# adaLN block: chunked linear attention, FIR branches, gating, routed experts

A Trainium2 kernel in raw Bass, and a series of changes to it. Each change is traced through the code, then its result is given.

The block runs in stages, each with its own buffers and a `Block` in which the engines run their own programs and meet only through semaphores. `stage_front` turns the input into keys, queries and values in 16 chunks of 32 tokens and carries a recurrent state; `stage_back` mixes the FIR and attention branches, adds the residual in `ps_o`, and normalises the result; `stage_experts` gathers rows, runs each expert and scatters the weighted output back. In `stage_back` the loop is skewed: at step i the engines handle unit t = i, m = i - 1, n = i - 2 and l = i - 3. Several buffers are doubled by the parity of the unit, and `need(eng, sem, n)` waits for count n + 1, or for nothing when n is negative.

## The inputs

The reference program's inputs, by name, type and shape:

~~~text
L0_attn_hidden_states: float32 [16, 512, 128]
L0_attn_Wq: float32 [128, 128]
L0_attn_Wk: float32 [128, 128]
L0_attn_Wv: float32 [128, 128]
L0_attn_Wb: float32 [128, 8]
L0_attn_conv_q_w: float32 [128, 4]
L0_attn_conv_k_w: float32 [128, 4]
L0_attn_conv_v_w: float32 [128, 4]
L0_attn_fir_short_w: float32 [8, 16, 3]
L0_attn_fir_long_w: float32 [8, 16, 31]
L0_attn_floor_W: float32 [128, 8]
L0_attn_floor_b: float32 [8]
L0_attn_fus_W1: float32 [128, 256]
L0_attn_fus_b1: float32 [256]
L0_attn_fus_W2: float32 [256, 32]
L0_attn_fus_b2: float32 [32]
L0_attn_norm_pf_w: float32 [16]
L0_attn_norm_o_w: float32 [16]
L0_attn_Wo: float32 [128, 128]
L0_ffn_router_w1: float32 [128, 128]
L0_ffn_router_w2: float32 [128, 16]
L0_ffn_w1: float32 [16, 128, 256]
L0_ffn_w2: float32 [16, 128, 256]
L0_ffn_w3: float32 [16, 256, 128]
L0_c: float32 [16, 128]
L0_wmod: float32 [128, 768]
~~~

## The kernel

This version passes the check below. Parts that the changes do not touch are left out, as marked.

~~~python
from contextlib import ExitStack
import concourse.bass as bass
from concourse import mybir
FP = mybir.dt.float32
U32 = mybir.dt.uint32
ALU = mybir.AluOpType
ACT = mybir.ActivationFunctionType
AXX = mybir.AxisListType.X
P = 128
NB, S, D = 16, 512, 128
NH, DH = 8, 16
C = 32
NCH = S // C
NJ = S // P
TAPS, FIR_S, FIR_L = 4, 3, 31
NF = 256
NG = 4
E, DFF, CAP, RH = 16, 256, 32, 128
NQ, G2 = 4, 2
NI = NB * G2
BAND = 2 * P - 1
LN_EPS = RMS_EPS = 1e-5
L2_EPS = 1e-6
CMAX = 0.2
SA, CA, GA, SB_, CB, GB = range(6)
K_T, B_T, Q_T, V_T = range(4)
CHG = 8
NCG = D // CHG
def cut(t, start, n):
    return t[:, start:start + n] if isinstance(start, int) else t[:, bass.ds(start, n)]
# ... lines 31 to 56 left out
def landed(eng, sems, t, u, dmas=1):
    eng.wait_ge(sems[u], (t - u + 2) * 8 * dmas)
class Ctx:
    def __init__(self, nc, stack):
        self.nc, self.stack = nc, stack
    def sb(self, name, shape, dt=FP):
        return self.stack.enter_context(self.nc.sbuf_tensor(name, shape, dt))
    def ps(self, name):
        return self.stack.enter_context(self.nc.psum_tensor(name, [P, 512], FP))
    def sem(self, name):
        return self.stack.enter_context(self.nc.semaphore(name))
def stage_setup(nc, g, a):
    DRAWN = 3 + 3 * NQ + NB // 2 - 1
    with ExitStack() as stack:
# ... lines 71 to 89 left out
        SILU_DONE, GATE_ROWS_DONE = 1, 2
        block = stack.enter_context(nc.Block())
        weights = g.weights + [(Wqkv[:, n, :], w) for n, w in enumerate(a.Wqkv)] \
            + [(taps_row[:, n, :], w.rearrange("(u o) k -> u (o k)", u=1).broadcast_to([P, D * TAPS])) for n, w in enumerate(a.taps)] \
            + [(W2[:, :, :], a.fus_W2.rearrange("(m p) n -> p m n", p=P)), (floor_W[:, :], a.floor_W), (Wb[:, :], a.Wb)]
        @block.sync
        def _(sp):
            sp.dma_start(c_in[:, :], a.c).then_inc(c_ready, 16)
            sp.dma_start(wmod[:, :], a.wmod).then_inc(c_ready, 16)
            for dst, src in weights[::2]:
                sp.dma_start(dst, src, allow_slow_non_contiguous=True).then_inc(w_in, 16)
            sp.wait_ge(act_done, GATE_ROWS_DONE)
            sp.dma_start(a.gate_rows.rearrange("k b d -> b k d"), gates_row[:, :, :]).then_inc(rows_moved, 16)
            sp.wait_ge(rows_moved, 16)
            for bp in range(4):
                sp.dma_start(g.gb_rows[32 * bp:32 * bp + 32, :, :, :],
                             a.gate_rows[1].rearrange("(t h e) d -> h t e d", t=2, h=4)[bp:bp + 1]
                             .broadcast_to([32, 2, 2, D])).then_inc(rows_moved, 16)
            sp.wait_ge(band_ready, 2)
            sp.dma_start(a.band, band[:, :]).then_inc(band_out, 16)
            sp.wait_ge(rows_moved, 16 * 5)
            sp.wait_ge(band_out, 16)
            sp.wait_ge(w_in, 16 * len(weights))
        @block.scalar
        def _(act):
            for dst, src in weights[1::2]:
                act.dma_start(dst, src, allow_slow_non_contiguous=True).then_inc(w_in, 16)
            act.wait_ge(c_turned, 1)
            act.activation(c_act[:, :], ps_c[:, 0:NB], ACT.Silu).then_inc(act_done, 1)
            act.wait_ge(row_ready, 1)
            act.activation(gates_row[:, :, :], ps_row[0:NB, 0:2 * D].rearrange("b (k d) -> b k d", k=2),
                           ACT.Copy).then_inc(act_done, 1)
        @block.gpsimd
        def _(pool):
# ... lines 124 to 128 left out
            pool.memset(g.eps_rms[:, :], DH * RMS_EPS ** 2).then_inc(cleared, 1)
            pool.memset(g.eps_ln[:, :], LN_EPS).then_inc(g.constants, 1)
            pool.wait_ge(cleared, 6)
            pool.wait_ge(g.constants, 1)
# ... lines 133 to 154 left out
        def _(pe):
            pe.wait_ge(c_ready, 32)
            pe.wait_ge(drawn, 1)
            pe.transpose(ps_c[:, 0:NB], c_in[:, :], g.ident[0:NB, 0:NB]).then_inc(c_turned, 1)
            pe.wait_ge(act_done, SILU_DONE)
            for n in range(6):
                last = pe.matmul(ps_mod[:, n * NB:(n + 1) * NB], wmod[:, n * D:(n + 1) * D], c_act[:, :],
                                 start=True, stop=True)
            last.then_inc(mod_ready, 1)
            pe.wait_ge(gate_ready, 1)
            for n, which in enumerate((GA, GB)):
                last = pe.transpose(ps_row[0:NB, n * D:(n + 1) * D], g.mod[:, which, :], g.ident[:, :])
            last.then_inc(row_ready, 1)
# ... lines 168 to 211 left out
FIRST = -10
D_K, D_Q, D_KT, D_W, D_KG, D_T, D_A = 3, 6, 6, 5, 5, 4, 4
def need(eng, sem, n, per=1):
    if n >= 0:
        eng.wait_ge(sem, (n + 1) * per)
def unit(n):
    return n if 0 <= n < NCH else None
def stage_front(nc, g, a):
    with ExitStack() as stack:
        k = Ctx(nc, stack)
        W = NB * C
# ... lines 223 to 227 left out
        k_cm = [k.sb(f"f_k_cm{u}", [P, W]) for u in range(D_K)]
        q_cm = [k.sb(f"f_q_cm{u}", [P, W]) for u in range(D_Q)]
        v_pad = [k.sb(f"f_v_pad{u}", [P, NB, FIR_S - 1 + C]) for u in range(2)]
        square = [k.sb(f"f_square{n}", [P, W]) for n in "kq"]
        hid = [k.sb(f"f_hid{m}", [P, W]) for m in range(2)]
        k_tok = [k.sb(f"f_k_tok{u}", [P, W]) for u in range(D_KT)]
        v_tok = [k.sb(f"f_v_tok{u}", [P, W]) for u in range(2)]
        short, s_tok = k.sb("f_short", [P, W]), [k.sb(f"f_s_tok{u}", [P, W]) for u in range(2)]
        sm_tok = [k.sb(f"f_sm_tok{u}", [P, NB, 32]) for u in range(2)]
        sm_half = [k.sb(f"f_sm_half{u}", [P, NB, 16]) for u in range(2)]
        root, inv = k.sb("f_root", [P, NB, G2]), k.sb("f_inv", [P, NB, G2])
        beta, bn, gamma = k.sb("f_beta", [P, NB, G2]), k.sb("f_bn", [P, NB, G2]), k.sb("f_gamma", [P, NB, G2])
        kg_tok, kg_cm = k.sb("f_kg_tok", [P, W]), [k.sb(f"f_kg_cm{u}", [P, W]) for u in range(D_KG)]
        w_tok = [k.sb(f"f_w_tok{u}", [P, W]) for u in range(D_W)]
        heads_k, heads_q = k.sb("f_heads_k", [P, NB, G2, C]), k.sb("f_heads_q", [P, NB, G2, C])
        L = [k.sb(f"f_L{u}", [P, 2, C, C]) for u in range(2)]
        prod = k.sb("f_prod", [P, 2 * 240])
        TT = [k.sb(f"f_TT{u}", [P, NI * C]) for u in range(D_T)]
        attn = [k.sb(f"f_attn{u}", [P, NI, C]) for u in range(D_A)]
        r = k.sb("f_r", [P, W])
        u_wide, u_tok = k.sb("f_u_wide", [P, NB * 64]), k.sb("f_u_tok", [P, W])
        state = [k.sb(f"f_state{u}", [P, W]) for u in range(2)]
        o_wide, o_tok = k.sb("f_o_wide", [P, NB * 64]), [k.sb(f"f_o_tok{u}", [P, W]) for u in range(2)]
        ps_p = [k.ps(f"ps_p{u}") for u in range(2)]
        ps_r, ps_s = k.ps("ps_r"), k.ps("ps_s")
        ps_a, ps_b = (stack.enter_context(nc.psum_tensor(n, [P, 2 * W], FP)) for n in ("ps_a", "ps_b"))
        names = """ln_step ln_var ln_root ln_inv ln_ready xh_ready x_ps h_ready halo_ready
                   k_ps v_ps q_ps f0_ps f1_ps sm_ps silu_k silu_v silu_q square_k square_q gelu_0 gelu_1
                   v_halo k_turned v_turned short_step short_done s_turned sm_turned sm_halved
                   nk_root nk_inv beta_ready pool_step gamma_ready kg_turned kg_ready w_ready heads_ready
                   gl_ps ga_ps L_taken attn_ready L_masked solved TT_ready
                   state_ready r_ps r_ready u_ps u_ready u_copied s_ps o1_ps o_ps o_turned o_copied""".split()
        s = {n: nc.alloc_semaphore(name="f_" + n) for n in names}
        xs_in = [nc.alloc_semaphore(name=f"f_xs_in{u}") for u in range(3)]
        v_out, s_out, sm_out, o_out = ([nc.alloc_semaphore(name=f"f_{n}_out{u}") for u in range(2)] for n in ("v", "s", "sm", "o"))
        own = [*s.values(), *xs_in, *v_out, *s_out, *sm_out, *o_out]
        quad = lambda q: slice(32 * q, 32 * q + 32)
        by_seq = lambda x: x.rearrange("p (b c) -> p b c", b=NB)
        SOLVE = 60
        block = stack.enter_context(nc.Block())
        bank, before, count = {}, {}, []
        for i in range(FIRST, NCH):
            for kind, n in [(x, unit(i + 5)) for x in ("k", "v", "q", "f0", "f1", "sm")] + [("x", unit(i + 9))]:
                if n is not None:
# ... lines 272 to 285 left out
        def _(sp):
            def load_x(n):
                need(sp, s["xh_ready"], n - 3)
                sp.dma_start(x_in[n % 3][:, :, :], a.x[4 * (n % 4):4 * (n % 4) + 4, n // 4 * P:n // 4 * P + P, :]
                             .rearrange("b p d -> p b d")).then_inc(xs_in[n % 3], 16)
            def store(dst, t, src, sems):
                sp.dma_start(dst[t], src).then_inc(sems[t % 2], 16)
            for n in range(3):
                load_x(n)
            for i in range(FIRST, NCH):
                t = unit(i + 5)
                if t is not None:
                    need(sp, s["v_turned"], t)
                    store(a.v_tok, t, v_tok[t % 2][:, :], v_out)
                    need(sp, s["s_turned"], t)
                    store(a.s_tok, t, s_tok[t % 2][:, :], s_out)
                if unit(i) is not None:
                    need(sp, s["o_copied"], i)
                    store(a.o_tok, i, o_tok[i % 2][:, :], o_out)
                m = unit(i + 4)
                if m is not None:
                    need(sp, s["sm_halved"], m)
                    store(a.logits, m, sm_half[m % 2][:, :, :].rearrange("p b r -> p (b r)"), sm_out)
                n = unit(i + 12)
                if n is not None and n >= 3:
                    load_x(n)
            for sems in (v_out, s_out, sm_out, o_out):
                for sem in sems:
                    sp.wait_ge(sem, 16 * NCH // 2)
        @block.gpsimd
        def _(pool):
            pool.memset(state[1][:, :], 0.0).then_inc(s["state_ready"], 1)
            done = 0
            def then(ins):
# ... lines 320 to 357 left out
        def _(act):
# ... lines 359 to 363 left out
            for i in range(FIRST, NCH):
                t = unit(i + 4)
                if t is not None:
                    need(act, s["sm_turned"], t)
                    need(act, s["nk_inv"], t - 1)
                    act.activation(root[:, :, :], sm_tok[t % 2][:, :, 12:14], ACT.Sqrt, bias=g.eps_l2[:, :]).then_inc(s["nk_root"], 1)
                n = unit(i + 9)
                if n is not None:
                    need(act, s["ln_var"], n)
                    need(act, s["ln_ready"], n - 1)
                    act.activation(dev[:, :], mv[:, :, 1], ACT.Sqrt, bias=g.eps_ln[:, :]).then_inc(s["ln_root"], 1)
                if t is not None:
                    need(act, s["gamma_ready"], t - 1)
                    act.activation(beta[:, :, :], sm_tok[t % 2][:, :, 10:12], ACT.Tanh, scale=0.5).then_inc(s["beta_ready"], 1)
                    if t >= 2:
                        act.wait_ge(sm_out[t % 2], 16 * (t // 2))
                    act.activation(sm_half[t % 2][:, :, :], sm_tok[t % 2][:, :, 0:16], ACT.Copy).then_inc(s["sm_halved"], 1)
                t = unit(i + 5)
                if t is not None:
# ... lines 383 to 387 left out
                    need(act, s["sm_ps"], t - 1)
                    act.activation(square[0][:, :], k_cm[t % D_K][:, :], ACT.Square).then_inc(s["square_k"], 1)
                if n is not None:
                    need(act, s["ln_ready"], n)
                    need(act, s["x_ps"], n - 1)
                    for m in range(4):
                        last = act.activation(xh[:, m, :], x_in[n % 3][:, m, :], ACT.Identity, bias=shift[:, m:m + 1], scale=rstd[:, m:m + 1])
                    last.then_inc(s["xh_ready"], 1)
                if t is not None:
                    need(act, s["v_ps"], t)
# ... lines 398 to 401 left out
                if unit(i) is not None:
                    need(act, s["u_ready"], i)
                    need(act, s["o_ps"], i - 1)
                    take_valid(u_tok, u_wide).then_inc(s["u_copied"], 1)
                    need(act, s["s_ps"], i)
                    need(act, s["r_ps"], i - 1)
                    need(act, s["o1_ps"], i - 1)
                    for n2 in range(G2):
                        cols = slice(n2 * DH, (n2 + 1) * DH)
                        last = act.activation(by_seq(state[i % 2][:, :])[:, :, cols], by_seq(ps_s[:, :])[:, :, cols], ACT.Copy,
                                              scale=g.pair_mask[:, n2 * DH:n2 * DH + 1])
                    last.then_inc(s["state_ready"], 1)
                if t is not None:
                    need(act, s["q_ps"], t)
# ... lines 416 to 418 left out
                    need(act, s["sm_ps"], t - 1)
                    act.activation(square[1][:, :], q_cm[t % D_Q][:, :], ACT.Square).then_inc(s["square_q"], 1)
                    for m in range(2):
                        need(act, s[f"f{m}_ps"], t)
                        need(act, s["sm_ps"], t - 1)
                        act.activation(hid[m][:, :], ps_p[bank[f"f{m}", t]][:, :], ACT.Gelu, bias=g.fus_b1[:, m:m + 1]).then_inc(s[f"gelu_{m}"], 1)
                if unit(i) is not None:
                    need(act, s["o_turned"], i)
# ... lines 427 to 450 left out
        def _(pe):
# ... lines 452 to 472 left out
            for i in range(FIRST, NCH):
# ... lines 474 to 511 left out
                if d is not None:
                    need(pe, s["attn_ready"], min(d + 3, NCH - 1))
                    need(pe, s["o_turned"], d - 1)
                    per_pair(double(ps_b), narrow(state[(d - 1) % 2]),
                             lambda b, q: q_cm[d % D_Q][quad(q), b * C:b * C + C].unsqueeze(1).broadcast_to([32, G2, C]), in_bank, stop=False)\
                        .then_inc(s["o1_ps"], 1)
                    need(pe, s["u_copied"], d)
                    per_pair(double(ps_b), narrow(u_tok), lambda b, q: attn[d % D_A][quad(q), 2 * b:2 * b + 2, :].rearrange("p g c -> p (g c)"), never)\
                        .then_inc(s["o_ps"], 1)
                if t is not None:
                    ps = free_bank(pe, "sm", t)
# ... lines 523 to 531 left out
                if n is not None:
                    ps = free_bank(pe, "x", n)
                    need(pe, s["xh_ready"], n)
                    for m in range(4):
                        last = pe.transpose(ps[:, m * P:(m + 1) * P], xh[:, m, :], g.ident[:, :])
                    last.then_inc(s["x_ps"], 1)
        @block.vector
        def _(dve):
            def solve(p, first, last):
                M = L[p % 2]
                for m in range(first, last):
# ... lines 543 to 548 left out
                    dve.tensor_tensor(tmp, M[:, :, m + 1:, m:m + 1].broadcast_to([P, 2, rows, cols]),
                                      M[:, :, m:m + 1, 0:cols].broadcast_to([P, 2, rows, cols]), ALU.mult).then_inc(s["solved"], 1)
                    need(dve, s["solved"], at)
                    dve.tensor_tensor(M[:, :, m + 1:, 0:cols], M[:, :, m + 1:, 0:cols], tmp, ALU.add).then_inc(s["solved"], 1)
            by_head = lambda x: x[:, :].rearrange("p (n d) -> p n d", d=DH)
            wide = lambda x: x[:, :, :].rearrange("p b g -> p (b g)").unsqueeze(2).broadcast_to([P, NI, DH])
            for i in range(FIRST, NCH):
# ... lines 556 to 560 left out
                if d is not None:
                    need(dve, s["r_ps"], d)
                    need(dve, s["w_ready"], d)
                    need(dve, s["u_ps"], d - 1)
                    dve.tensor_tensor(r[:, :], ps_r[:, :], w_tok[d % D_W][:, :], ALU.subtract).then_inc(s["r_ready"], 1)
                if t4 is not None:
                    need(dve, s["nk_root"], t4)
                    need(dve, s["gamma_ready"], t4 - 1)
                    dve.reciprocal(inv[:, :, :], root[:, :, :]).then_inc(s["nk_inv"], 1)
                if n is not None:
                    need(dve, s["ln_root"], n)
                    need(dve, s["xh_ready"], n - 1)
                    dve.reciprocal(rstd[:, :], dev[:, :]).then_inc(s["ln_inv"], 1)
                    need(dve, s["ln_inv"], n)
                    dve.scalar_tensor_tensor(shift[:, :], mv[:, :, 0], -1.0, rstd[:, :], ALU.mult, ALU.mult).then_inc(s["ln_ready"], 1)
                if t3 is not None:
                    need(dve, s["gl_ps"], t3)
# ... lines 578 to 581 left out
                    dve.tensor_tensor(attn[t3 % D_A][:, :, :], ps_b[:, :].rearrange("p (n i) -> p n i", i=C),
                                      g.causal[:, :].unsqueeze(1).broadcast_to([P, NI, C]), ALU.mult).then_inc(s["attn_ready"], 1)
                part(0, 4)
                if d is not None:
                    need(dve, s["u_ps"], d)
                    need(dve, s["s_ps"], d - 1)
                    need(dve, s["u_copied"], d - 1)
                    dve.transpose(u_wide[:, :], ps_a[:, :]).then_inc(s["u_ready"], 1)
                if t4 is not None:
                    need(dve, s["gamma_ready"], t4)
                    need(dve, s["kg_ready"], t4 - 1)
                    dve.tensor_tensor(by_head(kg_tok), by_head(k_tok[t4 % D_KT]), wide(gamma), ALU.mult).then_inc(s["kg_turned"], 1)
                    need(dve, s["r_ready"], t4 - D_W)
                    dve.tensor_tensor(by_head(w_tok[t4 % D_W]), by_head(v_tok[t4 % 2]), wide(bn), ALU.mult).then_inc(s["w_ready"], 1)
                    need(dve, s["kg_turned"], t4)
                    need(dve, s["r_ps"], t4 - D_KG)
                    need(dve, s["heads_ready"], t4 - D_KG)
                    dve.transpose(kg_cm[t4 % D_KG][:, :], kg_tok[:, :]).then_inc(s["kg_ready"], 1)
                part(4, 9)
                if t is not None:
# ... lines 602 to 609 left out
                if d is not None:
                    need(dve, s["o_ps"], d)
                    need(dve, s["o_copied"], d - 1)
                    dve.transpose(o_wide[:, :], ps_b[:, :]).then_inc(s["o_turned"], 1)
                if t is not None:
                    need(dve, s["v_halo"], t)
# ... lines 616 to 623 left out
                    if t >= 2:
                        dve.wait_ge(s_out[t % 2], 16 * (t // 2))
                    dve.transpose(s_tok[t % 2][:, :], short[:, :]).then_inc(s["s_turned"], 1)
                part(9, 13)
                if n1 is not None:
# ... lines 629 to 631 left out
                    for m in range(4):
                        dve.bn_stats(st[:, m, :], x_in[n1 % 3][:, m, :]).then_inc(s["ln_step"], 1)
                    need(dve, s["ln_step"], 4 * n1 + 3)
                    for m in range(4):
# ... lines 636 to 644 left out
                if i % 2 == 1:
                    for m in (i + 1, i + 2):
                        if unit(m) is not None:
                            need(dve, s["solved"], (m // 2 + 1) * SOLVE - 1)
                            need(dve, s["u_ps"], m - D_T)
                            dve.transpose(TT[m % D_T][:, :].rearrange("p (n i) -> p i n", i=C), L[m // 2 % 2][:, m % 2, :, :]).then_inc(s["TT_ready"], 1)
    nc.clear_and_free_semaphores(own)
    with nc.Block():
        pass
def stage_back(nc, g, a):
    with ExitStack() as stack:
        k = Ctx(nc, stack)
        W = NB * C
# ... lines 658 to 660 left out
        y_all = [k.sb(f"b_y{u}", [P, 4, NB, C]) for u in range(2)]
        gate = [k.sb(f"b_gate{u}", [P, 4 * NI, NG]) for u in range(3)]
        floor = k.sb("b_floor", [P, 4 * NI])
        top, nq = k.sb("b_top", [P, 4 * NI]), k.sb("b_nq", [P, 4 * NI])
        minus_half = k.sb("b_minus_half", [P, 4])
        ga_rows, WoB = k.sb("b_ga_rows", [P, NB, D]), k.sb("b_WoB", [P, NB, D])
        rb = k.sb("b_rb", [NB, RH])
        acc, sq = [k.sb(f"b_acc{u}", [P, W]) for u in range(2)], k.sb("b_sq", [P, W])
        by_v, by_o = k.sb("b_by_v", [P, W]), k.sb("b_by_o", [P, W])
        sums, factor = k.sb("b_sums", [P, NI]), k.sb("b_factor", [P, NI])
        normed, nT = k.sb("b_normed", [P, W]), [k.sb(f"b_nT{u}", [P, W]) for u in range(2)]
        x1, xh = ([k.sb(f"b_{n}{u}", [P, 4, D]) for u in range(2)] for n in ("x1", "xh"))
        st, mv = k.sb("b_st", [P, 4, 6]), k.sb("b_mv", [P, 4, 2])
        rstd, shift = k.sb("b_rstd", [P, 4]), k.sb("b_shift", [P, 4])
        hT, rh, lg = [k.sb(f"b_hT{u}", [P, W]) for u in range(2)], k.sb("b_rh", [P, W]), [k.sb(f"b_lg{u}", [E, W]) for u in range(2)]
        ps_y = [k.ps(f"b_ps_y{u}") for u in range(2)]
        ps_o = [k.ps(f"b_ps_o{u}") for u in range(2)]
        ps_t, ps_r1, ps_r2 = k.ps("b_ps_t"), k.ps("b_ps_r1"), k.ps("b_ps_r2")
        names = """fir_ready WoB_ready rb_ps rb_ready y_ps y_ready gate_step shifted gates_exp q_root factor_root exponent eps_added gates_ready
                   prod_step add_step acc_ready sq_ready sums_step sums_ready factor_ready normed_ready nT_ready
                   x_ps o_ps x1_ready st_ready var_ready rstd_ready shift_ready xh_ready
                   t_ps hT_ready r1_ps rh_ready r2_ps lg_ready""".split()
        s = {n: k.sem("b_" + n) for n in names}
        w_in, ga_in = k.sem("b_w_in"), k.sem("b_ga_in")
        sm_q, v_q = [k.sem(f"b_sm_q{u}") for u in range(4)], [k.sem(f"b_v_q{u}") for u in range(4)]
        so_in, xs_in = [k.sem(f"b_so_in{u}") for u in range(3)], [k.sem(f"b_xs_in{u}") for u in range(3)]
        x1_out, xh_out, lg_out = ([k.sem(f"b_{n}_out{u}") for u in range(2)] for n in ("x1", "xh", "lg"))
        quad = lambda q: slice(32 * q, 32 * q + 32)
        heads = lambda x: x[:, :].rearrange("p (n d) -> p n d", d=DH)
        seqs = lambda x: x[:, :].rearrange("p (b c) -> p b c", c=C)
        LAST = NCH + 3
        block = stack.enter_context(nc.Block())
        def gate_of(n, t):
            return gate[t // 4 % 3][:, t % 4 * NI:(t % 4 + 1) * NI, n:n + 1].broadcast_to([P, NI, DH])
        @block.sync
        def _(sp):
# ... lines 697 to 699 left out
            def load_unit(t):
                need(sp, s["prod_step"], 3 * (t - 3) + 2)
                sp.dma_start(s_in[t % 3][:, :], a.s_tok[t]).then_inc(so_in[t % 3], 16)
                sp.dma_start(o_in[t % 3][:, :], a.o_tok[t]).then_inc(so_in[t % 3], 16)
                need(sp, s["x_ps"], t - 3)
                for b in range(4):
# ... lines 706 to 711 left out
            load_unit(1)
            sp.dma_start(ga_rows[:, :, :], a.gate_rows[0:1].broadcast_to([P, NB, D])).then_inc(ga_in, 16)
            load_unit(2)
            load_quarter(2)
            load_quarter(3)
            for i in range(LAST):
# ... lines 718 to 720 left out
                if t is not None:
                    need(sp, s["x1_ready"], t)
                    for b in range(4):
                        sp.dma_start(a.rows(a.out, t, b), x1[t % 2][quad(b), :, :]).then_inc(x1_out[t % 2], 16)
                    need(sp, s["xh_ready"], t)
                    for b in range(4):
# ... lines 727 to 736 left out
        def _(pool):
            done = 0
            def inverse_root(out, src, eps, sem):
                nonlocal done
                done += 1
                pool.tensor_scalar(out, src, eps, None, ALU.add).then_inc(s["eps_added"], 1)
                pool.wait_ge(s["eps_added"], done)
                pool.tensor_tensor(out, out, minus_half[:, :], ALU.pow).then_inc(sem, 1)
            pool.memset(minus_half[:, :], -0.5).then_inc(s["exponent"], 1)
            pool.wait_ge(s["exponent"], 1)
            for i in range(LAST):
                m = unit(i - 1)
                if m is not None:
                    need(pool, s["var_ready"], m)
                    need(pool, s["xh_ready"], m - 1)
                    inverse_root(rstd[:, :], mv[:, :, 1], LN_EPS, s["rstd_ready"])
        @block.scalar
        def _(act):
            def gate_functions(j):
                z, zf = gate[j % 3], floor
                act.wait_ge(sm_q[j], 16)
                need(act, s["gates_ready"], j - 1)
                act.activation(nq[:, :].rearrange("p (n g) -> p n g", g=G2), sm_all[:, 4 * j:4 * j + 4, :, 14:16].rearrange("p t b g -> p (t b) g"),
                               ACT.Sqrt, bias=g.eps_l2[:, :]).then_inc(s["q_root"], 1)
                need(act, s["shifted"], j)
                act.activation(z[:, :, 3], z[:, :, 3], ACT.Tanh, scale=0.5)
                act.activation(zf[:, :], zf[:, :], ACT.Tanh, scale=0.5)
                act.activation(z[:, :, 0:3], z[:, :, 0:3], ACT.Exp).then_inc(s["gates_exp"], 1)
            act.wait_ge(w_in, 64)
            act.activation(fir[:, :, :, :], window[:, :, :, ::-1], ACT.Copy).then_inc(s["fir_ready"], 1)
            gate_functions(0)
            act.wait_ge(s["rb_ps"], 1)
            act.activation(rb[:, :], ps_r1[0:NB, 0:RH], ACT.Copy).then_inc(s["rb_ready"], 1)
            gate_functions(1)
            for i in range(LAST):
                t, m, n, l = unit(i), unit(i - 1), unit(i - 2), unit(i - 3)
                if m is not None:
                    need(act, s["o_ps"], m)
                    if m >= 2:
                        act.wait_ge(x1_out[m % 2], 64 * (m // 2))
                    need(act, s["var_ready"], m - 2)
                    act.activation(x1[m % 2][:, :, :].rearrange("p b d -> p (b d)"), ps_o[m % 2][:, :], ACT.Copy).then_inc(s["x1_ready"], 1)
                if l is not None:
                    need(act, s["r2_ps"], l)
                    if l >= 2:
                        act.wait_ge(lg_out[l % 2], 16 * (l // 2))
                    act.activation(lg[l % 2][:, :], ps_r2[0:E, :], ACT.Copy).then_inc(s["lg_ready"], 1)
                if t is not None:
                    need(act, s["acc_ready"], t)
                    need(act, s["sums_ready"], t - 1)
                    act.activation(sq[:, :], acc[t % 2][:, :], ACT.Square).then_inc(s["sq_ready"], 1)
                    need(act, s["sums_ready"], t)
                    need(act, s["normed_ready"], t - 1)
                    act.activation(factor[:, :], sums[:, :], ACT.Sqrt, bias=g.eps_rms[:, :]).then_inc(s["factor_root"], 1)
                if m is not None:
                    need(act, s["shift_ready"], m)
# ... lines 793 to 795 left out
                    for c in range(4):
                        last = act.activation(xh[m % 2][:, c, :], x1[m % 2][:, c, :], ACT.Identity, bias=shift[:, c:c + 1], scale=rstd[:, c:c + 1])
                    last.then_inc(s["xh_ready"], 1)
                if t is not None and t % 4 == 2 and t // 4 + 2 < 4:
                    gate_functions(t // 4 + 2)
# ... lines 801 to 805 left out
        def _(pe):
            v_cols = v_all[:, :, :, :].rearrange("p t b c -> p c (t b)")
            def long_fir(j, f, half):
                if half == 0:
                    need(pe, s["y_ready"], 4 * j + f - 2)
                    if f == 0:
                        pe.wait_ge(v_q[j], 16)
                lo = max(4 * j - 1, 0) * NB
                n = (4 * j + 3) * NB - lo
                for c in range(8 * f + 4 * half, 8 * f + 4 * half + 4):
                    for q in range(NQ):
                        out = ps_y[f % 2][quad(q), (c - 8 * f) * 64:(c - 8 * f + 1) * 64]
                        pe.matmul(out, fir[quad(q), c, 1, :], v_cols[quad(q), c, 4 * j * NB:(4 * j + 4) * NB], start=True, stop=False, skip_group_check=True)
                        last = pe.matmul(out[:, 64 - n:], fir[quad(q), c, 0, :], v_cols[quad(q), c, lo:lo + n], start=False, stop=True, skip_group_check=True)
                if half == 1:
                    last.then_inc(s["y_ps"], 1)
            pe.matmul(ps_r1[0:NB, 0:RH], g.mod[:, SB_, :], g.rw1[:, :], start=True, stop=True).then_inc(s["rb_ps"], 1)
            pe.wait_ge(s["fir_ready"], 1)
            for f in range(4):
                for half in range(2):
                    long_fir(0, f, half)
            for i in range(LAST):
# ... lines 828 to 834 left out
                if m is not None:
# ... lines 836 to 838 left out
                    for b in range(NB):
                        last = pe.matmul(ps_o[m % 2][quad(b % 4), b // 4 * D:(b // 4 + 1) * D], nT[m % 2][:, b * C:(b + 1) * C], WoB[:, b, :],
                                         start=False, stop=True, skip_group_check=True)
                    last.then_inc(s["o_ps"], 1)
                if l is not None:
                    need(pe, s["rh_ready"], l)
# ... lines 845 to 848 left out
                    long_fir(*fir_step, 0)
                if n is not None:
                    if n == 0:
                        pe.wait_ge(s["rb_ready"], 1)
                    need(pe, s["rh_ready"], n - 1)
                    pe.matmul(ps_r1[:, :], rb[:, :], g.ident[0:NB, 0:NB].unsqueeze(2).broadcast_to([NB, NB, C]), start=True, stop=False)
                    need(pe, s["hT_ready"], n)
                    pe.matmul(ps_r1[:, :], g.rw1[:, :], hT[n % 2][:, :], start=False, stop=True).then_inc(s["r1_ps"], 1)
                if fir_step:
                    long_fir(*fir_step, 1)
                if t is not None:
                    pe.wait_ge(xs_in[t % 3], 64 * (t // 3 + 1))
                    need(pe, s["x1_ready"], t - 2)
                    pe.matmul(ps_o[t % 2][:, :], g.ident[:, :], x_in[t % 3][:, :], start=True, stop=False, skip_group_check=True).then_inc(s["x_ps"], 1)
        @block.vector
        def _(dve):
            done = 0
            def then(*ins):
                nonlocal done
                done += len(ins)
                for x in ins:
                    x.then_inc(s["gate_step"], 1)
                dve.wait_ge(s["gate_step"], done)
            def gates_before(j):
                z, zf, r = gate[j % 3], floor, sm_all[:, 4 * j:4 * j + 4, :, :].rearrange("p t b n -> p (t b) n")
# ... lines 874 to 907 left out
            dve.wait_ge(ga_in, 16)
            dve.tensor_tensor(WoB[:, :, :], ga_rows[:, :, :], g.Wo[:, :].unsqueeze(1).broadcast_to([P, NB, D]), ALU.mult).then_inc(s["WoB_ready"], 1)
            gates_after(0)
            gates_before(1)
# ... lines 912 to 914 left out
            for i in range(LAST):
# ... lines 916 to 925 left out
                    dve.tensor_tensor(heads(by_o), heads(o_in[t % 3]), gate_of(2, t), ALU.mult).then_inc(s["prod_step"], 1)
                if n is not None:
                    need(dve, s["t_ps"], n)
                    need(dve, s["r1_ps"], n - 2)
                    dve.tensor_tensor(seqs(hT[n % 2]), seqs(ps_t), g.mod[:, CB, :].unsqueeze(2).broadcast_to([P, NB, C]), ALU.mult).then_inc(s["hT_ready"], 1)
                if t is not None:
                    need(dve, s["prod_step"], 3 * t + 1)
                    dve.tensor_tensor(acc[t % 2][:, :], acc[t % 2][:, :], by_v[:, :], ALU.add).then_inc(s["add_step"], 1)
                    need(dve, s["prod_step"], 3 * t + 2)
                    need(dve, s["y_ready"], 4 * (t // 4) + 3)
                    dve.tensor_tensor(by_o[:, :], by_o[:, :], y_all[t // 4 % 2][:, t % 4, :, :].rearrange("p b c -> p (b c)"), ALU.add).then_inc(s["add_step"], 1)
                if m is not None:
                    need(dve, s["x1_ready"], m)
                    need(dve, s["var_ready"], m - 1)
                    for c in range(4):
                        dve.bn_stats(st[:, c, :], x1[m % 2][:, c, :]).then_inc(s["st_ready"], 1)
                    need(dve, s["st_ready"], 4 * m + 3)
                    need(dve, s["rstd_ready"], m - 1)
                    need(dve, s["shift_ready"], m - 1)
                    for c in range(4):
                        last = dve.bn_aggr(mv[:, c, :], st[:, c, :])
                    last.then_inc(s["var_ready"], 1)
                if t is not None:
                    need(dve, s["add_step"], 2 * t + 1)
                    dve.tensor_tensor(acc[t % 2][:, :], acc[t % 2][:, :], by_o[:, :], ALU.add).then_inc(s["acc_ready"], 1)
                    if t // 4 + 1 < 4:
                        gate_long(t // 4 + 1, t % 4)
                if m is not None:
                    need(dve, s["rstd_ready"], m)
                    dve.scalar_tensor_tensor(shift[:, :], mv[:, :, 0], -1.0, rstd[:, :], ALU.mult, ALU.mult).then_inc(s["shift_ready"], 1)
                if t is not None:
                    need(dve, s["sq_ready"], t)
                    dve.tensor_tensor(heads(sq), heads(sq), g.pf_sq[:, :].unsqueeze(1).broadcast_to([P, NI, DH]), ALU.mult).then_inc(s["sums_step"], 1)
                    need(dve, s["sums_step"], t)
                    dve.tensor_reduce(sums[:, :], heads(sq), AXX, ALU.add).then_inc(s["sums_ready"], 1)
                    if t % 4 == 2 and t // 4 + 2 < 4:
                        gates_before(t // 4 + 2)
                    need(dve, s["factor_root"], t)
                    dve.reciprocal(factor[:, :], factor[:, :]).then_inc(s["factor_ready"], 1)
                    need(dve, s["factor_ready"], t)
                    dve.scalar_tensor_tensor(heads(normed), heads(acc[t % 2]), DH ** 0.5, factor[:, :].unsqueeze(2).broadcast_to([P, NI, DH]),
                                             ALU.mult, ALU.mult).then_inc(s["normed_ready"], 1)
# ... lines 968 to 988 left out
        def _(sp):
            for t in range(2):
                sp.dma_start(lg[:, t, :], a.route[8 * t:8 * t + 8].rearrange("b e s -> (b e) s")).then_inc(loaded, 16)
            sp.wait_ge(loaded, 32)
        @block.scalar
        def _(act):
            act.wait_ge(neg_ready, 1)
            for t in range(2):
                act.activation(junk[:, t, :], lg[:, t, :], ACT.Exp, bias=neg[:, t:t + 1], accum_out=tot[:, t:t + 1])
            for t in range(2):
                last = act.activation(best[:, t, :], best[:, t, :], ACT.Exp, bias=neg[:, t:t + 1])
            last.then_inc(exp_ready, 1)
# ... lines 1001 to 1034 left out
def stage_experts(nc, g, a):
    with ExitStack() as stack:
        k = Ctx(nc, stack)
        N = NB * CAP
        NGR = N // P
        AHEAD = 4
# ... lines 1041 to 1059 left out
        def _(sp):
            for t in range(E):
                need(sp, s["y_ready"], t - 3)
                sp.dma_start(w1[t % 3][:, :], a.w1[t:t + 1].rearrange("e d f -> d (e f)")).then_inc(w_in[t % 3], 16)
                sp.dma_start(w2[t % 3][:, :], a.w2[t:t + 1].rearrange("e d f -> d (e f)")).then_inc(w_in[t % 3], 16)
                sp.dma_start(w3[t % 3][:, :, :], a.w3[t:t + 1].rearrange("e (m p) d -> p (e m) d", p=P)).then_inc(w_in[t % 3], 16)
        @block.gpsimd
        def _(pool):
            def gather(t):
                need(pool, s["x_turned"], t - AHEAD)
                for n in range(NGR):
                    pool.indirect_dma_start(got[t % AHEAD][:, n * D:(n + 1) * D], None, flat_xh,
                                            bass.IndirectOffsetOnAxis(ap=g.slot_row[:, t, n:n + 1], axis=0))\
                        .then_inc(got_in[t % AHEAD], 16)
            def add(t):
                need(pool, s["added"], t - 1, 16 * NGR)
                need(pool, s["y_done"], t)
                for n in range(NGR):
                    pool.indirect_dma_start(flat_out, bass.IndirectOffsetOnAxis(ap=g.slot_row[:, t, n:n + 1], axis=0),
                                            y[t % 2][:, n * D:(n + 1) * D], None, compute_op=ALU.add)\
                        .then_inc(s["added"], 16)
            for t in range(AHEAD - 1):
                gather(t)
            for t in range(E):
                if t + AHEAD - 1 < E:
                    gather(t + AHEAD - 1)
                add(t)
            pool.wait_ge(s["added"], 16 * NGR * E)
        @block.tensor
        def _(pe):
            def fetch(t):
                pe.wait_ge(got_in[t % AHEAD], 16 * NGR * (t // AHEAD + 1))
                need(pe, s["x_scaled"], t - 1)
                for n in range(NGR):
                    last = pe.transpose(ps_x[:, n * P:(n + 1) * P], got[t % AHEAD][:, n * D:(n + 1) * D], g.ident[:, :])
                last.then_inc(s["x_turned"], 1)
            fetch(0)
            for t in range(E):
                u = t % 3
                need(pe, s["x_ready"], t)
                pe.wait_ge(w_in[u], 48 * (t // 3 + 1))
                need(pe, s["act_ready"], t - 1)
                for m in range(2):
                    last = pe.matmul(ps_g[m][:, :], w1[u][:, m * P:(m + 1) * P], xT[:, :], start=True, stop=True)
                last.then_inc(s["gate_ready"], 1)
                need(pe, s["gu_ready"], t - 1)
                for m in range(2):
                    last = pe.matmul(ps_v[m][:, :], w2[u][:, m * P:(m + 1) * P], xT[:, :], start=True, stop=True)
                last.then_inc(s["value_ready"], 1)
                if t + 1 < E:
                    fetch(t + 1)
                need(pe, s["gu_ready"], t)
                need(pe, s["y_done"], t - 1)
                for n in range(NGR):
                    for m in range(2):
                        last = pe.matmul(ps_y[:, n * D:(n + 1) * D], gu[:, m, n * P:(n + 1) * P], w3[u][:, m, :],
                                         start=(m == 0), stop=(m == 1))
                last.then_inc(s["y_ready"], 1)
        @block.scalar
        def _(act):
            for t in range(E):
                need(act, s["gate_ready"], t)
                need(act, s["gu_ready"], t - 1)
                for m in range(2):
                    last = act.activation(act_g[:, m, :], ps_g[m][:, :], ACT.Silu)
                last.then_inc(s["act_ready"], 1)
        @block.vector
        def _(dve):
            cb = g.mod_slot[:, 0, :].unsqueeze(2).broadcast_to([P, NB, CAP])
            sb = g.mod_slot[:, 1, :].unsqueeze(2).broadcast_to([P, NB, CAP])
            def modulate(t):
                need(dve, s["x_turned"], t)
                need(dve, s["value_ready"], t - 1)
                dve.tensor_tensor(groups(xT[:, :]), groups(ps_x[:, :]), cb, ALU.mult).then_inc(s["x_scaled"], 1)
                need(dve, s["x_scaled"], t)
                dve.tensor_tensor(groups(xT[:, :]), groups(xT[:, :]), sb, ALU.add).then_inc(s["x_ready"], 1)
            modulate(0)
            for t in range(E):
                need(dve, s["act_ready"], t)
                need(dve, s["value_ready"], t)
                need(dve, s["y_ready"], t - 1)
                for m in range(2):
                    last = dve.tensor_tensor(gu[:, m, :], act_g[:, m, :], ps_v[m][:, :], ALU.mult)
                last.then_inc(s["gu_ready"], 1)
                if t + 1 < E:
                    modulate(t + 1)
                need(dve, s["y_ready"], t)
                need(dve, s["added"], t - 2, 16 * NGR)
                for n in range(NGR):
                    last = dve.scalar_tensor_tensor(y[t % 2][:, n * D:(n + 1) * D], ps_y[:, n * D:(n + 1) * D],
                                                    g.slot_w[:, t, n:n + 1],
                                                    g.gb_rows[:, n // 2, n % 2, :], ALU.mult, ALU.mult)
                last.then_inc(s["y_done"], 1)
class Part:
    pass
def adaln_block_kernel(nc, L0_attn_hidden_states, L0_attn_Wq, L0_attn_Wk, L0_attn_Wv, L0_attn_Wb, L0_attn_conv_q_w,
# ... lines 1156 to 1162 left out
    def dram(name, shape):
        return nc.dram_tensor(name, shape, FP).ap()
# ... lines 1165 to 1209 left out
_INS = ['L0_attn_hidden_states', 'L0_attn_Wq', 'L0_attn_Wk', 'L0_attn_Wv', 'L0_attn_Wb', 'L0_attn_conv_q_w',
# ... lines 1211 to 1214 left out
_OUTS = [((NB, S, D), 'float32')]
def kernel(**inputs):
# ... lines 1217 to 1222 left out
    for name in _INS:
        x = _np.ascontiguousarray(inputs[name])
        arrays[f"in_{name}_dram"] = x
        args.append(nc.dram_tensor(f"in_{name}_dram", x.shape, _mybir.dt.from_np(x.dtype), kind="ExternalInput").ap())
    for i, (shape, dtype) in enumerate(_OUTS):
        dt = _mybir.dt.from_np(_np.dtype(dtype))
        args.append(nc.dram_tensor(f"out_{i}_dram", shape, dt, kind="ExternalOutput").ap())
# ... lines 1230 to 1234 left out
~~~

## The check

Each version is built for the chip and then run in the instruction-level simulator with its race detector on. The run must end, and the outputs must be finite and agree with the reference within bounds. A version can fail by a data race (a PSUM bank conflict among them), a semaphore race, a deadlock, NaN or inf, wrong values, a read of memory that it has not written, or a refusal by the build. The simulator fills memory that was never written with NaN and refuses most reads of bytes that still belong to an earlier tile.

## Change 1, to the kernel above

~~~diff
--- before.py
+++ after.py
@@ -774,7 +774,6 @@
                     need(act, s["o_ps"], m)
                     if m >= 2:
                         act.wait_ge(x1_out[m % 2], 64 * (m // 2))
-                    need(act, s["var_ready"], m - 2)
                     act.activation(x1[m % 2][:, :, :].rearrange("p b d -> p (b d)"), ps_o[m % 2][:, :], ACT.Copy).then_inc(s["x1_ready"], 1)
                 if l is not None:
                     need(act, s["r2_ps"], l)
@@ -858,6 +857,7 @@
                     long_fir(*fir_step, 1)
                 if t is not None:
                     pe.wait_ge(xs_in[t % 3], 64 * (t // 3 + 1))
+                    need(pe, s["var_ready"], t - 2)
                     need(pe, s["x1_ready"], t - 2)
                     pe.matmul(ps_o[t % 2][:, :], g.ident[:, :], x_in[t % 3][:, :], start=True, stop=False, skip_group_check=True).then_inc(s["x_ps"], 1)
         @block.vector
@@ -935,10 +935,10 @@
                     need(dve, s["y_ready"], 4 * (t // 4) + 3)
                     dve.tensor_tensor(by_o[:, :], by_o[:, :], y_all[t // 4 % 2][:, t % 4, :, :].rearrange("p b c -> p (b c)"), ALU.add).then_inc(s["add_step"], 1)
                 if m is not None:
-                    need(dve, s["x1_ready"], m)
+                    need(dve, s["o_ps"], m)
                     need(dve, s["var_ready"], m - 1)
                     for c in range(4):
-                        dve.bn_stats(st[:, c, :], x1[m % 2][:, c, :]).then_inc(s["st_ready"], 1)
+                        dve.bn_stats(st[:, c, :], ps_o[m % 2][:, c * D:(c + 1) * D]).then_inc(s["st_ready"], 1)
                     need(dve, s["st_ready"], 4 * m + 3)
                     need(dve, s["rstd_ready"], m - 1)
                     need(dve, s["shift_ready"], m - 1)
~~~

The change makes `bn_stats` read `ps_o` after `o_ps` instead of `x1` after `x1_ready`, and moves the `var_ready` wait from the `x1` Copy to the matmul that restarts `ps_o`. Two things are to be checked: whether `ps_o[t % 2]` is restarted only after both of its readers have finished, and whether the `xh` activations read `x1[m % 2]` only after its Copy has completed.

`ps_o[t % 2]` now has two readers per unit: the Scalar Copy, which raises `x1_ready`, and four `bn_stats`, which raise `st_ready`. `bn_aggr` stands behind `need(dve, s["st_ready"], 4 * m + 3)`, so `var_ready` covers all four. The matmul waits for both semaphores at count t - 1, and the restart follows both readers.

The `xh` activations wait for `shift_ready`, which descends from `rstd_ready`, `var_ready` and `st_ready`. That chain now begins at `o_ps`, so it no longer carries the Copy. Up to m = 14 Scalar's `sums_ready` wait behind the Square of the same step still covers it; at m = 15 no printed wait does, a second fault. It lies later than the first one.

The first lies between the two readers. `ps_o` is [P, 512] in fp32: 2,048 bytes a partition, one bank, read on all 128 partitions by both engines. At m = 0 the Copy waits only for `o_ps` at 1, and `bn_stats` waits for the same count. Neither waits for the other. The Trainium skill ("PSUM — Partial Sum Buffer") states that two engines reading one bank and quadrant together collide and get wrong data. The two reads race on unit 0.

Verdict: it fails with a data race.

Result: the version failed with a data race.

~~~text
PsumBankConflict: PSUM bank conflict (core 0): Activation READ(b_ps_o0) and the earlier DVE READ(b_ps_o0) both use PSUM bank 2, partitions 0-31, and nothing orders them: the earlier instruction is DVE instruction #996 and engine Activation is only synchronized with DVE instructions through #989. Two engines may not access one 2048-byte PSUM bank within the same 32-partition quadrant at the same time, reads included and whether or not their bytes overlap (here partitions 0-127 on DVE and 0-127 on Activation): the bank is one single-ported RAM per partition and the hardware does not arbitrate. On trn2 the NEFF runs to completion and NRT reports TRAINIUM_NC_ERROR_TYPE_PSUM_COLLISION (NRT_EXEC_COMPLETED_WITH_ERR, code 1004), a colliding read can return corrupted data and a colliding Activation or DVE write is mostly dropped; measured for every pairing of a PE write, an Activation read or write and a DVE read or write in one block, clean across quadrants and across banks. Order the two with a semaphore wait, or put them on different banks. (neuron-cc's scheduler fences such pairs, in a pass concourse does not run; Tile serializes the accesses to each PSUM bank.)
[cut]
~~~

## Change 2, to the kernel above

~~~diff
--- before.py
+++ after.py
@@ -670,15 +670,15 @@
         sums, factor = k.sb("b_sums", [P, NI]), k.sb("b_factor", [P, NI])
         normed, nT = k.sb("b_normed", [P, W]), [k.sb(f"b_nT{u}", [P, W]) for u in range(2)]
         x1, xh = ([k.sb(f"b_{n}{u}", [P, 4, D]) for u in range(2)] for n in ("x1", "xh"))
-        st, mv = k.sb("b_st", [P, 4, 6]), k.sb("b_mv", [P, 4, 2])
-        rstd, shift = k.sb("b_rstd", [P, 4]), k.sb("b_shift", [P, 4])
+        total, off, var = k.sb("b_total", [P, 4]), k.sb("b_off", [P, 4]), k.sb("b_var", [P, 4])
+        rstd, shift, junk = k.sb("b_rstd", [P, 4]), k.sb("b_shift", [P, 4]), k.sb("b_junk", [P, 4, D])
         hT, rh, lg = [k.sb(f"b_hT{u}", [P, W]) for u in range(2)], k.sb("b_rh", [P, W]), [k.sb(f"b_lg{u}", [E, W]) for u in range(2)]
         ps_y = [k.ps(f"b_ps_y{u}") for u in range(2)]
         ps_o = [k.ps(f"b_ps_o{u}") for u in range(2)]
         ps_t, ps_r1, ps_r2 = k.ps("b_ps_t"), k.ps("b_ps_r1"), k.ps("b_ps_r2")
         names = """fir_ready WoB_ready rb_ps rb_ready y_ps y_ready gate_step shifted gates_exp q_root factor_root exponent eps_added gates_ready
                    prod_step add_step acc_ready sq_ready sums_step sums_ready factor_ready normed_ready nT_ready
-                   x_ps o_ps x1_ready st_ready var_ready rstd_ready shift_ready xh_ready
+                   x_ps o_ps x1_ready off_ready var_ready rstd_ready shift_ready xh_ready
                    t_ps hT_ready r1_ps rh_ready r2_ps lg_ready""".split()
         s = {n: k.sem("b_" + n) for n in names}
         w_in, ga_in = k.sem("b_w_in"), k.sem("b_ga_in")
@@ -749,7 +749,7 @@
                 if m is not None:
                     need(pool, s["var_ready"], m)
                     need(pool, s["xh_ready"], m - 1)
-                    inverse_root(rstd[:, :], mv[:, :, 1], LN_EPS, s["rstd_ready"])
+                    inverse_root(rstd[:, :], var[:, :], LN_EPS, s["rstd_ready"])
         @block.scalar
         def _(act):
             def gate_functions(j):
@@ -858,7 +858,7 @@
                     long_fir(*fir_step, 1)
                 if t is not None:
                     pe.wait_ge(xs_in[t % 3], 64 * (t // 3 + 1))
-                    need(pe, s["x1_ready"], t - 2)
+                    need(pe, s["var_ready"], t - 2)
                     pe.matmul(ps_o[t % 2][:, :], g.ident[:, :], x_in[t % 3][:, :], start=True, stop=False, skip_group_check=True).then_inc(s["x_ps"], 1)
         @block.vector
         def _(dve):
@@ -936,15 +936,8 @@
                     dve.tensor_tensor(by_o[:, :], by_o[:, :], y_all[t // 4 % 2][:, t % 4, :, :].rearrange("p b c -> p (b c)"), ALU.add).then_inc(s["add_step"], 1)
                 if m is not None:
                     need(dve, s["x1_ready"], m)
-                    need(dve, s["var_ready"], m - 1)
-                    for c in range(4):
-                        dve.bn_stats(st[:, c, :], x1[m % 2][:, c, :]).then_inc(s["st_ready"], 1)
-                    need(dve, s["st_ready"], 4 * m + 3)
-                    need(dve, s["rstd_ready"], m - 1)
                     need(dve, s["shift_ready"], m - 1)
-                    for c in range(4):
-                        last = dve.bn_aggr(mv[:, c, :], st[:, c, :])
-                    last.then_inc(s["var_ready"], 1)
+                    dve.tensor_scalar(off[:, :], total[:, :], -D ** -1.5, None, ALU.mult).then_inc(s["off_ready"], 1)
                 if t is not None:
                     need(dve, s["add_step"], 2 * t + 1)
                     dve.tensor_tensor(acc[t % 2][:, :], acc[t % 2][:, :], by_o[:, :], ALU.add).then_inc(s["acc_ready"], 1)
@@ -952,7 +945,7 @@
                         gate_long(t // 4 + 1, t % 4)
                 if m is not None:
                     need(dve, s["rstd_ready"], m)
-                    dve.scalar_tensor_tensor(shift[:, :], mv[:, :, 0], -1.0, rstd[:, :], ALU.mult, ALU.mult).then_inc(s["shift_ready"], 1)
+                    dve.scalar_tensor_tensor(shift[:, :], off[:, :], D ** 0.5, rstd[:, :], ALU.mult, ALU.mult).then_inc(s["shift_ready"], 1)
                 if t is not None:
                     need(dve, s["sq_ready"], t)
                     dve.tensor_tensor(heads(sq), heads(sq), g.pf_sq[:, :].unsqueeze(1).broadcast_to([P, NI, DH]), ALU.mult).then_inc(s["sums_step"], 1)
~~~

The change replaces `st` and `mv` with `total`, `off` and `var`, takes `bn_stats` and `bn_aggr` out, and makes the matmul that restarts `ps_o` wait on `var_ready`. Two things are to be checked: whether every count awaited on `var_ready` is reached by an increment, and whether `total` and `var` are written before `off` and `rstd` are computed from them.

`last.then_inc(s["var_ready"], 1)` goes out with the `bn_aggr` loop, and the diff adds no increment in its place. Pool asks for count 1 at m = 0, and the Copy and the matmul ask for it at unit 2. Those waits have lost their source, which is a stall and a second fault.

`total` and `var` are new names, so only added lines can use them. `total` occurs in `k.sb("b_total", [P, 4])` and as the source of `dve.tensor_scalar(off[:, :], total[:, :], -D ** -1.5, None, ALU.mult)`. `var` occurs in its allocation and in `inverse_root`. The Copy into `x1` is unchanged and has no accumulator output, so neither buffer is written.

The read comes before the stall. At i = 1, m = 0, the Copy's `m - 2` is negative, so it runs and raises `x1_ready` to 1; `shift_ready` at m - 1 asks nothing. Vector then reads 16 bytes per partition that `total` never received. `stage_front` has closed its own `ExitStack`, so those bytes are an earlier buffer's or unwritten, and the check refuses either.

Verdict: it reads memory that it has not written, or goes out of bounds.

Result: the version read memory that it had not written, or went out of bounds.

~~~text
RuntimeError: Attempt to read data for sbuf tensor b_total (id: 163) accessed memory that's potentially conflicting with
  - f_TT3 (line 63, 
~~~

## Change 3, to the kernel above

~~~diff
--- before.py
+++ after.py
@@ -670,15 +670,15 @@
         sums, factor = k.sb("b_sums", [P, NI]), k.sb("b_factor", [P, NI])
         normed, nT = k.sb("b_normed", [P, W]), [k.sb(f"b_nT{u}", [P, W]) for u in range(2)]
         x1, xh = ([k.sb(f"b_{n}{u}", [P, 4, D]) for u in range(2)] for n in ("x1", "xh"))
-        st, mv = k.sb("b_st", [P, 4, 6]), k.sb("b_mv", [P, 4, 2])
-        rstd, shift = k.sb("b_rstd", [P, 4]), k.sb("b_shift", [P, 4])
+        total, off, var = k.sb("b_total", [P, 4]), k.sb("b_off", [P, 4]), k.sb("b_var", [P, 4])
+        rstd, shift, junk = k.sb("b_rstd", [P, 4]), k.sb("b_shift", [P, 4]), k.sb("b_junk", [P, 4, D])
         hT, rh, lg = [k.sb(f"b_hT{u}", [P, W]) for u in range(2)], k.sb("b_rh", [P, W]), [k.sb(f"b_lg{u}", [E, W]) for u in range(2)]
         ps_y = [k.ps(f"b_ps_y{u}") for u in range(2)]
         ps_o = [k.ps(f"b_ps_o{u}") for u in range(2)]
         ps_t, ps_r1, ps_r2 = k.ps("b_ps_t"), k.ps("b_ps_r1"), k.ps("b_ps_r2")
         names = """fir_ready WoB_ready rb_ps rb_ready y_ps y_ready gate_step shifted gates_exp q_root factor_root exponent eps_added gates_ready
                    prod_step add_step acc_ready sq_ready sums_step sums_ready factor_ready normed_ready nT_ready
-                   x_ps o_ps x1_ready st_ready var_ready rstd_ready shift_ready xh_ready
+                   x_ps o_ps x1_ready off_ready var_ready rstd_ready shift_ready xh_ready
                    t_ps hT_ready r1_ps rh_ready r2_ps lg_ready""".split()
         s = {n: k.sem("b_" + n) for n in names}
         w_in, ga_in = k.sem("b_w_in"), k.sem("b_ga_in")
@@ -749,7 +749,7 @@
                 if m is not None:
                     need(pool, s["var_ready"], m)
                     need(pool, s["xh_ready"], m - 1)
-                    inverse_root(rstd[:, :], mv[:, :, 1], LN_EPS, s["rstd_ready"])
+                    inverse_root(rstd[:, :], var[:, :], LN_EPS, s["rstd_ready"])
         @block.scalar
         def _(act):
             def gate_functions(j):
@@ -774,8 +774,16 @@
                     need(act, s["o_ps"], m)
                     if m >= 2:
                         act.wait_ge(x1_out[m % 2], 64 * (m // 2))
-                    need(act, s["var_ready"], m - 2)
-                    act.activation(x1[m % 2][:, :, :].rearrange("p b d -> p (b d)"), ps_o[m % 2][:, :], ACT.Copy).then_inc(s["x1_ready"], 1)
+                    need(act, s["off_ready"], m - 1)
+                    for c in range(4):
+                        last = act.activation(x1[m % 2][:, c, :], ps_o[m % 2][:, c * D:(c + 1) * D], ACT.Copy, accum_out=total[:, c:c + 1])
+                    last.then_inc(s["x1_ready"], 1)
+                    need(act, s["off_ready"], m)
+                    need(act, s["rstd_ready"], m - 1)
+                    for c in range(4):
+                        last = act.activation(junk[:, c, :], ps_o[m % 2][:, c * D:(c + 1) * D], ACT.Square, bias=off[:, c:c + 1], scale=D ** -0.5,
+                                              accum_out=var[:, c:c + 1])
+                    last.then_inc(s["var_ready"], 1)
                 if l is not None:
                     need(act, s["r2_ps"], l)
                     if l >= 2:
@@ -936,15 +944,8 @@
                     dve.tensor_tensor(by_o[:, :], by_o[:, :], y_all[t // 4 % 2][:, t % 4, :, :].rearrange("p b c -> p (b c)"), ALU.add).then_inc(s["add_step"], 1)
                 if m is not None:
                     need(dve, s["x1_ready"], m)
-                    need(dve, s["var_ready"], m - 1)
-                    for c in range(4):
-                        dve.bn_stats(st[:, c, :], x1[m % 2][:, c, :]).then_inc(s["st_ready"], 1)
-                    need(dve, s["st_ready"], 4 * m + 3)
-                    need(dve, s["rstd_ready"], m - 1)
                     need(dve, s["shift_ready"], m - 1)
-                    for c in range(4):
-                        last = dve.bn_aggr(mv[:, c, :], st[:, c, :])
-                    last.then_inc(s["var_ready"], 1)
+                    dve.tensor_scalar(off[:, :], total[:, :], -D ** -1.5, None, ALU.mult).then_inc(s["off_ready"], 1)
                 if t is not None:
                     need(dve, s["add_step"], 2 * t + 1)
                     dve.tensor_tensor(acc[t % 2][:, :], acc[t % 2][:, :], by_o[:, :], ALU.add).then_inc(s["acc_ready"], 1)
@@ -952,7 +953,7 @@
                         gate_long(t // 4 + 1, t % 4)
                 if m is not None:
                     need(dve, s["rstd_ready"], m)
-                    dve.scalar_tensor_tensor(shift[:, :], mv[:, :, 0], -1.0, rstd[:, :], ALU.mult, ALU.mult).then_inc(s["shift_ready"], 1)
+                    dve.scalar_tensor_tensor(shift[:, :], off[:, :], D ** 0.5, rstd[:, :], ALU.mult, ALU.mult).then_inc(s["shift_ready"], 1)
                 if t is not None:
                     need(dve, s["sq_ready"], t)
                     dve.tensor_tensor(heads(sq), heads(sq), g.pf_sq[:, :].unsqueeze(1).broadcast_to([P, NI, DH]), ALU.mult).then_inc(s["sums_step"], 1)
~~~

The change moves the layer-norm statistics from `bn_stats` and `bn_aggr` to Scalar activations on `ps_o` that accumulate into `total` and `var`, with `off` computed between them. Two things are to be checked: whether the matmul restarting `ps_o[t % 2]` is ordered behind the Square activations of unit `t - 2`, and whether the waits on `x1_ready`, `off_ready` and `shift_ready` form no cycle.

The matmul waits for `x1_ready` at t - 1, which covers the Copies of unit t - 2 but not the Squares behind them. Earlier in the same Tensor iteration stands `need(pe, s["hT_ready"], n)` with n = t - 2. On Vector that `hT` product follows the `shift` of m = t - 2, one iteration earlier, which waits for `rstd_ready` at t - 1. Pool raises it only after `need(pool, s["var_ready"], m)`, hence after the Squares. Vector's queue is strict FIFO (the Trainium skill, "PSUM — Partial Sum Buffer"), so the restart follows them.

For unit m the steps are: Copies, after `off_ready` of m - 1; `off`, after `x1_ready` of m and `shift_ready` of m - 1; Squares, after `off_ready` of m and `rstd_ready` of m - 1; Pool's root; `shift`. Each waits on an earlier step or on unit m - 1, and Scalar reaches the Squares before its `acc_ready` wait. No circle closes. The same edges keep `total`, `off` and `var` until read, and the summed squares equal the variance.

Verdict: it passes the check.

Result: the version passed the check.

## Change 4, to the kernel above

~~~diff
--- before.py
+++ after.py
@@ -858,7 +858,7 @@
                     long_fir(*fir_step, 1)
                 if t is not None:
                     pe.wait_ge(xs_in[t % 3], 64 * (t // 3 + 1))
-                    need(pe, s["x1_ready"], t - 2)
+                    need(pe, s["var_ready"], t - 2)
                     pe.matmul(ps_o[t % 2][:, :], g.ident[:, :], x_in[t % 3][:, :], start=True, stop=False, skip_group_check=True).then_inc(s["x_ps"], 1)
         @block.vector
         def _(dve):
~~~

The change makes the matmul that restarts `ps_o[t % 2]` with `x_in` wait for `var_ready` of unit `t - 2` where it waited for `x1_ready`. Two things are to be checked: whether `var_ready` at that count implies that the Copy from `ps_o[t % 2]` into `x1` has finished, and whether `var_ready` can reach that count without work queued behind this matmul.

The Copy of unit t - 2 from `ps_o[t % 2]` raises `x1_ready`. On Vector, `need(dve, s["x1_ready"], m)` stands before the four `bn_stats` of a unit, `need(dve, s["st_ready"], 4 * m + 3)` stands before `bn_aggr`, and the last `bn_aggr` raises `var_ready`. Count t - 1 on `var_ready` therefore follows count t - 1 on `x1_ready`. `bn_stats` reads `x1`, so it adds no access to the bank, and the restart comes after the Copy.

For t below 2 the wait asks nothing. For t of 2 and more, the same Tensor iteration has already passed the unchanged `need(pe, s["hT_ready"], n)` with n = t - 2. Vector issues that `hT` product in iteration t, behind the `shift` of m = t - 2 in iteration t - 1; the Trainium skill ("TensorE: Matmul & The Clock Gate") gives its queue as strict FIFO. That `shift` waits for `rstd_ready` at t - 1, which Pool raises only after `var_ready` at t - 1. The count is thus reached before Tensor comes to the new wait, and nothing behind the matmul is required.

Verdict: it passes the check.

Result: the version passed the check.
